# Cross-attention with residual, then a top-two mixture-of-experts feed-forward layer

A Trainium2 kernel in raw Bass, and a series of changes to it. Each change is traced through the code, then its result is given.

The kernel takes 4096 rows as 32 tiles of 128. In a skewed pipeline, turn i works on tiles i + 2 down to i - 6: layer norm, projections, attention, the output projection with gate logits, and the choice and placing of two experts per row. SP and Pool move rows and weights, PE multiplies and transposes into eight PSUM banks, and ACT and DVE empty those banks and, with Pool, split values into high and low parts and do the arithmetic. Placed rows go to `sorted_rows` in DRAM, and a second loop runs 72 slots of 128 rows through the expert weights, after which the two expert results and the residual are summed. Orders between engines rest on named semaphores, most of whose counts are computed from the tile, pair or slot number.

## The inputs

The reference program's inputs, by name, type and shape:

~~~text
x: float32 [64, 64, 256]
ctx_2048: float32 [64, 64, 256]
L0_xattn_q_w: float32 [256, 256]
L0_xattn_q_b: float32 [256]
L0_xattn_k_w: float32 [256, 256]
L0_xattn_k_b: float32 [256]
L0_xattn_v_w: float32 [256, 256]
L0_xattn_v_b: float32 [256]
L0_xattn_k_img_w: float32 [256, 256]
L0_xattn_k_img_b: float32 [256]
L0_xattn_v_img_w: float32 [256, 256]
L0_xattn_v_img_b: float32 [256]
L0_xattn_o_w: float32 [256, 256]
L0_xattn_o_b: float32 [256]
L0_xattn_norm_q_w: float32 [256]
L0_xattn_norm_k_w: float32 [256]
L0_xattn_norm_k_img_w: float32 [256]
L0_ffn_gate_w: float32 [8, 256]
L0_ffn_w1: float32 [8, 352, 256]
L0_ffn_w2: float32 [8, 256, 176]
~~~

## The kernel

This version passes the check below. Parts that the changes do not touch are left out, as marked.

~~~python
from contextlib import ExitStack
import numpy as np
import concourse.bass as bass
from concourse import mybir
ALU = mybir.AluOpType
ACT = mybir.ActivationFunctionType
AX = mybir.AxisListType
F32 = mybir.dt.float32
F32R = mybir.dt.float32r
F16 = mybir.dt.float16
BF16 = mybir.dt.bfloat16
I32 = mybir.dt.int32
U32 = mybir.dt.uint32
P = 128
B, L, D = 64, 64, 256
NH, HD = 16, 16
NE, FI = 8, 176
KC = D // P
NB = P // L
T = B * L
NT = T // P
NPAIR = NH // 2
NQ = NPAIR // KC
KX = D + HD
VW = HD + 1
IMG_LEN = 257
DG = D + NE
assert L <= IMG_LEN
REG = T + P
ROWS = NE * REG + P
ROW = D + 2
NSLOT = 72
RING = 12
YRING = 4
assert NSLOT * P >= 2 * T + NE * (P - 1) - P + 1 and NSLOT % RING == 0 and RING % YRING == 0
EW = 2 * KC * FI + 2 * D
FA, FB = P, FI - P
WS = NE * EW // NT
assert WS * NT == NE * EW
SKEW = 4
LAST = NT + 6
class Tile:
    def __init__(self, j, s):
# ... lines 44 to 49 left out
        self.twins = j * 2 + s // 2
def need(eng, sem, value):
    if isinstance(value, int) and value <= 0:
        return
    eng.wait_ge(sem, value)
def need_alone(eng, passed, sem, value):
    need(eng, sem, value)
    if not isinstance(value, int):
        eng.sem_inc(passed, 1)
def build(nc, x, ctx_t, w_proj, w_out, w_exp, w_gate, bias, norm_q, norm_k, out):
    sorted_rows = nc.dram_tensor("sorted_rows", (ROWS, ROW), F32, kind="Internal").ap()
    expert_out = nc.dram_tensor("expert_out", (2 * T, D), F32, kind="Internal").ap()
# ... lines 62 to 64 left out
def build_in(nc, stack, x, ctx_t, w_proj, w_out, w_exp, w_gate, bias, norm_q, norm_k, out,
             sorted_rows, expert_out):
    def sb(name, shape, dt):
        return stack.enter_context(nc.sbuf_tensor(name, shape, dt))
    def sem(name):
        return stack.enter_context(nc.semaphore(name))
    bank = stack.enter_context(nc.psum_tensor("bank", [P, 8, 512], F32))
# ... lines 72 to 159 left out
    def words(t, pattern):
        return t.rearrange(pattern)
# ... lines 162 to 172 left out
    cum_of = cum_of.rearrange("p (e f) -> p e f", e=NE)
    cum = cum.rearrange("p (a e) -> p a e", a=2)
    tiles_i, count_i, pad_at = tiles_i.bitcast(I32), count_i.bitcast(I32), pad_at.bitcast(I32)
    fin_in = [we[:, n * 4 * D:(n + 1) * 4 * D].bitcast(F32).rearrange("p (k m d) -> p k m d", k=2, m=2)
              for we in (we_h, we_l) for n in range(NT // 4)]
    gate_cols = slice(D, DG)
    count_cols = slice(D, D + 3 * NE)
    mean_cols, fold_cols, o_cols = slice(0, NE), slice(NE, NE + KC * NE), slice(D, DG)
    def flat(t):
        return t.rearrange("p q l -> p (q l)")
    def k_parts(t, part):
        return kp[:, t.par, part].rearrange("p b c q l -> p (c q) b l")
    def q_part(dst, t, g):
        return dst[g * 2 * HD:(g + 1) * 2 * HD, t.par, :, :, g, :].rearrange("p b c l -> p c b l")
    def q_bank(g):
        return kq_bank[g * 2 * HD:(g + 1) * 2 * HD, 0:D].rearrange("p (c b l) -> p c b l", c=KC, b=NB)
# ... lines 189 to 211 left out
    S = {n: sem(n) for n in names}
    pair_names = "tops no_ready gap_ready choice_ready e_gap_ready routed place_ready filled_new place_sel place_sum place_set weight_set1 weight_set2 weight_set3".split()
    R = {n: sem(n) for n in pair_names}
# ... lines 215 to 219 left out
    F = {n: sem(n) for n in names2}
# ... lines 221 to 231 left out
    SETUP_POOL = 21
    SETUP_POOL_FIRST = 6
    SETUP_DVE = 15
    SETUP_DVE_QK = 13
    SETUP_DVE_ONES = 8
    WQK = 2 * KC * D
    def send_pads(eng, first):
        eng.wait_ge(plan, 1)
        for e in range(first, NE, 2):
            at = eng.value_load(pad_at[0:1, e:e + 1], min_val=0, max_val=NE * REG)
            eng.dma_start(sorted_rows[bass.ds(at, P), :], pad_rows[:, :]).then_inc(pads_sent, 16)
    @block.sync
    def _(sp):
# ... lines 245 to 258 left out
        def load_ctx(t):
            need_alone(sp, sp_passed, S["ct_ready"], t.n - 1)
            sp.dma_start(ctx_in[:, t.par, :], ctx_t[bass.ds(t.n * P, P), :]).then_inc(ctx_loaded[t.par], 16)
        def load_weights(t):
            need_alone(sp, sp_passed, S["we_ready"], t.n - 1)
            sp.dma_start(we_f[:, t.par, :], w_exp[bass.ds(t.n * P, P), :]).then_inc(we_loaded[t.par], 16)
        def spread_v(t):
            need_alone(sp, sp_passed, S["v_ready"], t.n + 1)
# ... lines 267 to 274 left out
        sp.dma_start(sorted_rows[NE * REG:ROWS, :], pad_rows[:, :]).then_inc(pads_sent, 16)
        def turn(j, s):
            if Tile(j, s + 2).live:
                load_ctx(Tile(j, s + 2))
            if Tile(j, s + 1).live and (not isinstance(j, int) or j * SKEW + s + 1 >= 2):
                load_weights(Tile(j, s + 1))
            if Tile(j, s).live:
                spread_v(Tile(j, s))
            if isinstance(j, int) and j * SKEW + s == 1:
                sp.dma_start(x1[:, 8:16, :], x_v[:, 8:16, :]).then_inc(x_third, 16)
            if isinstance(j, int) and j * SKEW + s in (3, 5):
                at = 16 if s == 3 else 24
                sp.dma_start(x1[:, at:at + 8, :], x_v[:, at:at + 8, :]).then_inc(x_rest, 16)
        turns_sp(sp, turn)
        send_pads(sp, 0)
        sp.wait_ge(plan, PLAN)
        def row_of(slot):
            return sp.value_load(slot_row[0:1, bass.ds(slot, 1)], min_val=0, max_val=NE * REG)
        def load_slot(r, at):
            sp.dma_start(hs[:, r, :], sorted_rows[bass.ds(at, P), :]).then_inc(hs_loaded[r], 16)
        first_rows = [row_of(r) for r in range(RING)]
        sp.wait_ge(pads_sent, 16 * (NE + 1))
        for s in range(SKEW):
            sp.wait_ge(row_sent[s], 2 * 16 * (NT // SKEW))
        for r, at in enumerate(first_rows):
            load_slot(r, at)
# ... lines 301 to 304 left out
        for r in range(4):
            sp.wait_ge(y_sent[r], 16 * NSLOT // YRING)
        ev = expert_out.rearrange("(k t p) d -> p k t d", k=2, p=P)
        for g in range(NT // 2):
            for k in range(2):
                sp.dma_start(fin_in[g][:, k, :, :], ev[:, k, 2 * g:2 * g + 2, :]).then_inc(fin_loaded[g], 16)
        sp.wait_ge(fin_stored, 16 * (NT // 2))
    @block.gpsimd
    def _(pool):
        done = [0]
        def setup(ins):
            done[0] += 1
            ins.then_inc(pool_setup, 1)
        def after():
            pool.wait_ge(pool_setup, done[0])
        def ctx_lo(t):
            need_alone(pool, pool_passed, S["ct_h_ready"], t.n + 1)
            need_alone(pool, pool_passed, S["k_projected"], t.n - 1)
            src = ctx_in[:, t.par, :].rearrange("p (c n) -> p c n", c=KC)
            pool.tensor_tensor(ct_l[:, t.par, :, :], src, ct_h[:, t.par, :, :].bitcast(F32),
                               ALU.subtract).then_inc(S["ct_ready"], 1)
        def weights_lo(t):
            need_alone(pool, pool_passed, S["we_h_ready"], t.n + 1)
            cols = bass.ds(t.n * WS, WS)
            pool.tensor_tensor(we_l[:, cols], we_f[:, t.par, :], we_h[:, cols].bitcast(F32),
                               ALU.subtract).then_inc(S["we_ready"], 1)
        def inv_sqrt(t, out_, tmp, in_, scale, eps, ready, mid, done_):
            need_alone(pool, pool_passed, ready, t.n + 1)
            pool.tensor_scalar(tmp, in_, scale, eps, ALU.mult, ALU.add).then_inc(mid, 1)
            need_alone(pool, pool_passed, mid, t.n + 1)
            pool.tensor_tensor(out_, tmp, half_neg[:, 0:tmp.shape[1]], ALU.pow).then_inc(done_, 1)
        def ln1(t):
            need_alone(pool, pool_passed, S["xn_ready"], t.n - 1)
            inv_sqrt(t, rstd[:, t.slot, :], veps[:, t.slot, :], mean_var[:, t.par, 1:2], 1.0, 1e-5,
                     S["ln1_mean"], S["ln1_veps"], S["ln1_rstd"])
            need_alone(pool, pool_passed, S["ln1_rstd"], t.n + 1)
            pool.tensor_scalar(shift[:, t.par, :], mean_var[:, t.par, 0:1], rstd[:, t.slot, :], -1.0, ALU.mult, ALU.mult
                               ).then_inc(S["ln1_shift"], 1)
        def qk_rms(t):
            need_alone(pool, pool_passed, S["qn_ready"], t.n - 1)
# ... lines 345 to 348 left out
        def ln2(t):
            need_alone(pool, pool_passed, S["row_ready"], t.n - 1)
            inv_sqrt(t, rstd2[:, t.slot, :], veps2[:, t.par, :], mean_var2[:, t.par, 1:2], 1.0, 1e-5,
                     S["ln2_mean"], S["ln2_veps"], S["ln2_rstd"])
        def weights(a, b, pp):
            need_alone(pool, pool_passed, R["e_gap_ready"], (a.pair + 1) * 2)
            need_alone(pool, pool_passed, S["row2_ready"], b.n + 1)
            w = row[:, :, a.slot:a.slot + 2, D + 1:D + 2].rearrange("p k m d -> p k (m d)")
            pool.tensor_scalar(one_e[:, :], e_gap[:, pp, :], 1.0, 1.0, ALU.mult, ALU.add).then_inc(R["weight_set1"], 1)
            need_alone(pool, pool_passed, R["weight_set1"], a.pair + 1)
            pool.tensor_tensor(w[:, 0, :], one_e[:, :], one_neg[:, :], ALU.pow).then_inc(R["weight_set2"], 1)
            need_alone(pool, pool_passed, R["weight_set2"], a.pair + 1)
            pool.tensor_tensor(w[:, 1, :], e_gap[:, pp, :], w[:, 0, :], ALU.mult).then_inc(R["weight_set3"], 1)
        def send(t):
# ... lines 363 to 368 left out
            for k in range(2):
                pool.indirect_dma_start(
                    sorted_rows, bass.IndirectOffsetOnAxis(ap=place_i[:, t.slot // 2, k, t.par:t.par + 1], axis=0),
                    row[:, k, t.slot, :], None, bounds_check=ROWS - 1, oob_is_err=False
                ).then_inc(row_sent[t.slot], 16)
        def turn(j, s):
            if Tile(j, s + 1).live:
                ctx_lo(Tile(j, s + 1))
            if Tile(j, s + 2).live:
                ln1(Tile(j, s + 2))
            if Tile(j, s).live:
                qk_rms(Tile(j, s))
            if s % 2 == 0 and Tile(j, s - 6).live:
                weights(Tile(j, s - 6), Tile(j, s - 5), (s - 6) // 2 % 2)
            if Tile(j, s - 6).live:
                send(Tile(j, s - 6))
            if Tile(j, s - 3).live:
                ln2(Tile(j, s - 3))
            if Tile(j, s).live:
                weights_lo(Tile(j, s))
# ... lines 389 to 442 left out
    def _(act):
# ... lines 444 to 448 left out
        def ln1_norm(t):
            act.wait_ge(S["ln1_shift"], t.n + 1)
            need(act, S["x_transposed"], t.n - 1)
            act.activation(xn[:, t.par, :], x1[:, t.at, :], ACT.Identity, bias=shift[:, t.par, :],
                           scale=rstd[:, t.slot, :]).then_inc(S["xn_ready"], 1)
        def k_hi(t):
            act.wait_ge(S["k_transposed"], t.n + 1)
# ... lines 456 to 470 left out
        def weights_hi(t):
            act.wait_ge(we_loaded[t.par], (t.twins + 1) * 16)
            act.copy(we_h[:, bass.ds(t.n * WS, WS)], we_f[:, t.par, :]).then_inc(S["we_h_ready"], 1)
        def row_copy(t):
            act.wait_ge(S["row_ready"], t.n + 1)
# ... lines 476 to 508 left out
        def softmax_exp(t):
            act.wait_ge(S["scored"], t.n + 1)
            need(act, S["weighed"], t.n - 1)
            act.activation(probs[:, t.par, :], score_bank, ACT.Exp).then_inc(S["probs_ready"], 1)
# ... lines 513 to 525 left out
        def turn(j, s):
            def tile(lag):
                t = Tile(j, s - lag)
                static = isinstance(j, int)
                t.twins_ok = not static or t.n >= 2
                t.quads_ok = not static or t.n >= 4
                t.at = t.n if static else bass.ds(t.n, 1)
                return t
            if tile(0).live:
                xt_hi(tile(0))
            if tile(1).live:
                k_hi(tile(1))
            if tile(-1).live:
                ln1_norm(tile(-1))
            if tile(-1).live:
                ctx_hi(tile(-1))
            if tile(1).live:
                t = tile(1)
                t.first = isinstance(j, int) and t.n == 0
                q_hi(t)
            if tile(2).live:
                neg_max_rows(tile(2))
            if tile(0).live:
                k_square(tile(0))
            if tile(0).live:
                q_square(tile(0))
            if tile(3).live:
                att_hi(tile(3))
            if tile(0).live:
                v_copy(tile(0))
            if tile(0).live:
                weights_hi(tile(0))
                k_scale(tile(0))
            if tile(4).live:
                row_copy(tile(4))
            if tile(2).live:
                softmax_exp(tile(2))
            if s % 2 == 1 and tile(5).live:
                gap_exp(tile(5), tile(4), (s - 5) // 2 % 2)
        def split_hi(n):
            act.wait_ge(w_loaded[n], 16)
            act.copy(wp_h[:, 2 * n:2 * n + 2, :, 0:D], wp_f[:, n * WQK:(n + 1) * WQK].rearrange(
                "p (m c n) -> p m c n", m=2, c=KC)).then_inc(w_hi_ready, 1)
# ... lines 569 to 586 left out
        def silu(m, p):
            act.wait_ge(F["gate_up"], m + 1)
            need(act, F["act_ready"], m - 1)
            act.activation(silu_g[:, p, :], bank[:, 2 + p, 0:FI], ACT.Silu).then_inc(F["silu_ready"], 1)
# ... lines 591 to 600 left out
        def turn2(j, r, static):
            i = j * RING + r
            if not static or i < NSLOT:
                hst_hi(i, r % 2)
            if not static or 0 <= i - 1 < NSLOT:
                silu(i - 1, (r - 1) % 2)
            if not static or 0 <= i - 2 < NSLOT:
                au_hi(i - 2, r % 2)
            if not static or 0 <= i - 3 < NSLOT:
                m = i - 3
                turnsback = (j * (RING // YRING) + (r - 3) // YRING) * 16
                y_copy(m, (r - 3) % YRING, turnsback if not static or m >= YRING else None, (r - 3) % 2)
        slots(act, turn2)
        ov = out.rearrange("(t p) d -> p t d", p=P)
        for g in range(NT // 2):
            act.wait_ge(fin_sum2, g + 1)
            act.dma_start(ov[:, 2 * g:2 * g + 2, :], fin_in[g][:, 0, :, :]).then_inc(fin_stored, 16)
    @block.vector
    def _(dve):
        done = [0]
        def setup(ins):
            done[0] += 1
            ins.then_inc(dve_setup, 1)
        def after():
            dve.wait_ge(dve_setup, done[0])
# ... lines 626 to 638 left out
        def centre_gate():
            dve.wait_ge(gate_w_loaded, 16)
            dve.wait_ge(mean_ready, 1)
            dve.tensor_tensor(gate_c[:, :, :], gate_w, mo_bank[:, mean_cols].unsqueeze(1).to_broadcast([P, KC, NE]),
                              ALU.subtract).then_inc(gate_centred, 1)
            dve.wait_ge(gate_centred, 1)
            for c in range(KC):
# ... lines 646 to 648 left out
        def split_gate(m, w):
            setup(dve.tensor_copy(wp_h[:, m, :, gate_cols], w))
            after()
            setup(dve.tensor_tensor(wp_l[:, m, :, gate_cols], w, wp_h[:, m, :, gate_cols].bitcast(F32), ALU.subtract))
        def fold_gate():
            dve.wait_ge(fold_ready, 1)
            o_gate, o_hl = mo_bank[0:2, o_cols], bias_hl[0:2, 3, gate_cols]
            dve.tensor_scalar(gate_o[:, :], o_gate, zero_one[:, 1:2], None, ALU.mult).then_inc(gate_done, 1)
            dve.tensor_copy(o_hl, o_gate).then_inc(gate_done, 1)
            fold = mo_bank[:, fold_cols].rearrange("p (c e) -> p c e", c=KC)
            dve.tensor_copy(wp_h[:, 3, :, gate_cols], fold).then_inc(gate_done, 1)
            dve.wait_ge(gate_done, 3)
            dve.scalar_tensor_tensor(o_hl, o_hl.bitcast(F32), zero_one[:, 0:1], gate_o[:, :], ALU.mult, ALU.add
                                     ).then_inc(gate_done, 1)
            dve.tensor_tensor(wp_l[:, 3, :, gate_cols], fold, wp_h[:, 3, :, gate_cols].bitcast(F32), ALU.subtract
                              ).then_inc(gate_done, 1)
        def split_lo(n):
            dve.wait_ge(w_hi_ready, n + 1)
# ... lines 667 to 675 left out
        def join_norms():
            dve.wait_ge(norms_loaded, 32)
            setup(dve.scalar_tensor_tensor(qk_norm[:, :], qk_norm[:, :], HD ** -0.5, k_norm, ALU.mult, ALU.mult))
        def ln1_stats(t, loaded):
            if loaded is not None:
                dve.wait_ge(loaded, 32 if loaded is x_rest else 16)
            dve.bn_stats(stats[:, t.par, :], x1[:, t.at, :]).then_inc(S["ln1_stats"], 1)
        def ln1_mean(t):
            need(dve, S["xn_ready"], t.n - 1)
            need_alone(dve, dve_passed, S["ln1_stats"], t.n + 1)
            dve.bn_aggr(mean_var[:, t.par, :], stats[:, t.par, :]).then_inc(S["ln1_mean"], 1)
        def xt_lo(t):
            dve.wait_ge(S["xt_h_ready"], t.n + 1)
            need(dve, S["projected"], t.n - 1)
            dve.tensor_tensor(xt_l[:, t.par, :, :], tr_bank[:, 0:D].rearrange("p (c n) -> p c n", c=KC),
                              xt_h[:, t.par, :, :].bitcast(F32), ALU.subtract).then_inc(S["xt_l_ready"], 1)
        def k_lo(t):
            dve.wait_ge(S["k_h_ready"], t.n + 1)
            need(dve, S["scored"], t.n - 1)
            dve.tensor_tensor(k_parts(t, 1), kq_bank.rearrange("p (x b l) -> p x b l", b=NB, l=L), k_parts(t, 0), ALU.subtract).then_inc(S["k_l_ready"], 1)
        def q_lo(t):
            dve.wait_ge(S["q_h_ready"], NQ * t.n + NQ)
# ... lines 698 to 726 left out
        def att_lo(t):
            dve.wait_ge(S["at_h_ready"], t.n + 1)
            need(dve, S["o_projected"], t.n - 1)
            dve.tensor_tensor(at_l[:, t.par, :, :], av_bank[:, 0:D].rearrange("p (c n) -> p c n", c=KC),
                              at_h[:, t.par, :, :].bitcast(F32), ALU.subtract).then_inc(S["at_l_ready"], 1)
        def q_scale(t):
            dve.wait_ge(S["qk_rstd"], t.n + 1)
            need(dve, S["q_transposed"], t.n)
            dve.scalar_tensor_tensor(qn, qp_bank[:, 0:D], r_qk[:, t.par, 0:1], qk_norm[:, :], ALU.mult, ALU.mult).then_inc(S["qn_ready"], 1)
        def gate_of_x(t):
            dve.wait_ge(S["q_squared"], t.n + 1)
            dve.tensor_scalar(x_gate[:, t.slot, :], qp_bank[:, gate_cols], veps[:, t.slot, :], rstd[:, t.slot, :],
                              ALU.mult, ALU.mult).then_inc(S["x_gate_ready"], 1)
        def residual(t):
            dve.wait_ge(S["o_projected"], t.n + 1)
            dve.tensor_tensor(x1[:, t.at, :], mo_bank[:, 0:D], x1[:, t.at, :], ALU.add).then_inc(S["x1_ready"], 1)
            dve.tensor_tensor(logit[:, t.par, :], mo_bank[:, gate_cols], x_gate[:, t.slot, :], ALU.add
                              ).then_inc(S["logit_ready"], 1)
            need_alone(dve, dve_passed, S["x1_ready"], t.n + 1)
            dve.bn_stats(stats2[:, t.par, :], x1[:, t.at, :]).then_inc(S["ln2_stats"], 1)
            need(dve, S["row_ready"], t.n - 1)
            need_alone(dve, dve_passed, S["ln2_stats"], t.n + 1)
            dve.bn_aggr(mean_var2[:, t.par, :], stats2[:, t.par, :]).then_inc(S["ln2_mean"], 1)
        def ln2_norm(t):
            dve.wait_ge(S["ln2_rstd"], t.n + 1)
            if t.quads_ok:
                dve.wait_ge(row_sent[t.slot], t.quad * 32)
            dve.tensor_scalar(row[:, 0, t.slot, 0:D], x1[:, t.at, :], mean_var2[:, t.par, 0:1], rstd2[:, t.slot, :],
                              ALU.subtract, ALU.mult).then_inc(S["row_ready"], 1)
        def choose(a, b, pp):
            if a.first:
# ... lines 758 to 762 left out
            for m in range(2):
                dve.max_index(top8_no[:, m, :], top8[:, m, :], logit[:, m, :]).then_inc(R["no_ready"], 1)
            dve.tensor_tensor(gap[:, pp, :], top8[:, :, 1], top8[:, :, 0], ALU.subtract).then_inc(R["gap_ready"], 1)
            dve.wait_ge(R["no_ready"], a.pair * 3 + 2)
            dve.tensor_copy(top_no[:, :, :], top8_no[:, :, 0:2]).then_inc(R["no_ready"], 1)
            dve.wait_ge(R["no_ready"], a.pair * 3 + 3)
            for k in range(2):
                dve.tensor_tensor(chosen[:, pp, k, :, :], expert_no[:, :].unsqueeze(1).to_broadcast([P, 2, NE]),
                                  top_no[:, :, k:k + 1].to_broadcast([P, 2, NE]), ALU.is_equal
                                  ).then_inc(R["choice_ready"], 1)
            dve.wait_ge(R["choice_ready"], a.pair * 3 + 2)
            dve.tensor_tensor(chosen_b[:, pp, :, :], chosen[:, pp, 0, :, :], chosen[:, pp, 1, :, :], ALU.add
                              ).then_inc(R["choice_ready"], 1)
        def route(a, b, pp):
            dve.wait_ge(R["routed"], a.pair + 1)
            counts = tr_bank[:, count_cols]
            dve.tensor_tensor(place[:, :, :], counts[:, 0:2 * NE].rearrange("p (m e) -> p m e", m=2),
                              filled[:, :].unsqueeze(1).to_broadcast([P, 2, NE]), ALU.add
                              ).then_inc(R["place_ready"], 1)
            dve.wait_ge(R["place_ready"], a.pair + 1)
            dve.tensor_tensor(filled[:, :], filled[:, :], counts[:, 2 * NE:3 * NE], ALU.add
                              ).then_inc(R["filled_new"], 1)
            dve.tensor_tensor(place_of[:, :, :, :], chosen[:, pp, :, :, :],
                              place[:, :, :].unsqueeze(1).to_broadcast([P, 2, 2, NE]), ALU.mult
                              ).then_inc(R["place_sel"], 1)
            dve.wait_ge(R["place_sel"], a.pair + 1)
            dve.tensor_reduce(place_f[:, :, :], place_of[:, :, :, :], AX.X, ALU.add).then_inc(R["place_sum"], 1)
            dve.wait_ge(R["place_sum"], a.pair + 1)
            if a.sent is not None:
                dve.wait_ge(row_sent[a.slot], a.sent)
                dve.wait_ge(row_sent[b.slot], a.sent)
            dve.tensor_copy(place_i[:, pp, :, :], place_f[:, :, :]).then_inc(R["place_set"], 1)
        def turn(j, s):
            def tile(lag):
                t = Tile(j, s - lag)
                static = isinstance(j, int)
                t.twins_ok = not static or t.n >= 2
                t.quads_ok = not static or t.n >= 4
                t.at = t.n if static else bass.ds(t.n, 1)
                t.sent = t.quad * 32 if t.quads_ok else None
                return t
            ahead = tile(-2) if tile(-2).live else None
            if tile(0).live:
                xt_lo(tile(0))
            if isinstance(j, int) and j == s == 0:
                rest_of_setup()
            if tile(1).live:
                k_lo(tile(1))
            if tile(2).live:
                find_max(tile(2))
            if ahead:
                n = j * SKEW + s + 2 if isinstance(j, int) else None
                ln1_stats(ahead, {2: x_second, 8: x_third, 9: x_rest}.get(n))
            if tile(2).live:
                neg_max_hi(tile(2))
            if tile(3).live:
                invert_sums(tile(3))
            if tile(2).live:
                neg_max_lo(tile(2))
            if tile(3).live:
                normalise(tile(3))
            if ahead:
                ln1_mean(ahead)
            if tile(1).live:
                q_lo(tile(1))
            if tile(4).live:
                ln2_norm(tile(4))
            if tile(3).live:
                att_lo(tile(3))
            if s % 2 == 1 and tile(5).live:
                route(tile(5), tile(4), (s - 5) // 2 % 2)
            if isinstance(j, int) and j == s == 0:
                fold_gate()
            if tile(0).live:
                gate_of_x(tile(0))
                q_scale(tile(0))
            if tile(3).live:
                residual(tile(3))
            if s % 2 == 0 and tile(4).live:
                a = tile(4)
                a.first = isinstance(j, int) and a.n == 0
                choose(a, tile(3), (s - 4) // 2 % 2)
# ... lines 845 to 858 left out
        steps = [0]
        def step(ins):
            steps[0] += 1
            ins.then_inc(plan, 1)
        def stepped():
            dve.wait_ge(plan, steps[0])
        dve.wait_ge(R["filled_new"], NT // 2)
        step(dve.tensor_copy(pad_at[:, :], filled[0:1, :]))
        dve.wait_ge(S["weighed"], NT)
        step(dve.memset(act_u[:, :, FI:2 * P], 0.0))
        step(dve.scalar_tensor_tensor(count_i[:, :], filled[0:1, :], float(P - 1), region_no[:, :],
# ... lines 870 to 895 left out
        def hst_lo(m, p):
            dve.wait_ge(F["h2_h_ready"], m + 1)
            need(dve, F["gate_up"], m - 1)
            dve.tensor_tensor(hst_l[:, p, :, :], bank[:, p, 0:D].rearrange("p (c n) -> p c n", c=KC),
                              hst_h[:, p, :, :].bitcast(F32), ALU.subtract).then_inc(F["h2_l_ready"], 1)
        def gate_mult(m, p, r):
            dve.wait_ge(F["silu_ready"], m + 1)
            need(dve, F["act_transposed"], m - 1)
            dve.scalar_tensor_tensor(act_u[:, p, 0:FI], silu_g[:, p, :], hs[:, r, D + 1:D + 2], bank[:, 2 + p, FI:2 * FI],
                                     ALU.mult, ALU.mult).then_inc(F["act_ready"], 1)
        def au_lo(m, p):
            dve.wait_ge(F["au_h_ready"], m + 1)
            need(dve, F["y_done"], m - 1)
            dve.tensor_tensor(au_l[:, p, :, :], bank[:, 4 + p, 0:2 * P].rearrange("p (n m) -> p n m", n=2),
                              au_h[:, p, :, :].bitcast(F32), ALU.subtract).then_inc(F["au_l_ready"], 1)
        def turn2(j, r, static):
            i = j * RING + r
            if not static or i < NSLOT:
                hst_lo(i, r % 2)
            if not static or 0 <= i - 1 < NSLOT:
                gate_mult(i - 1, (r - 1) % 2, (r - 1) % RING)
            if not static or 0 <= i - 2 < NSLOT:
                au_lo(i - 2, r % 2)
        slots(dve, turn2)
        for g in range(NT // 2):
            dve.wait_ge(fin_loaded[g], 32)
            v = fin_in[g][:, 0, :, :]
            dve.tensor_tensor(v, v, fin_in[g][:, 1, :, :], ALU.add).then_inc(fin_sum1, 1)
            dve.wait_ge(fin_sum1, g + 1)
            dve.tensor_tensor(v, v, x1[:, 2 * g:2 * g + 2, :], ALU.add).then_inc(fin_sum2, 1)
    @block.tensor
    def _(pe):
        pe.wait_ge(pool_setup, SETUP_POOL_FIRST)
        QM, KM, VM, OM = range(4)
        def three(dst, a_h, a_l, b_h, b_l, start, stop):
            pe.matmul(dst, a_h, b_h, start=start, stop=False)
            pe.matmul(dst, a_h, b_l, start=False, stop=False)
            return pe.matmul(dst, a_l, b_h, start=False, stop=stop)
        def project(dst, a_h, a_l, m, cols):
            for c in range(KC):
                three(dst, a_h[:, c, :], a_l[:, c, :], wp_h[:, m, c, 0:cols], wp_l[:, m, c, 0:cols], c == 0, False)
            return pe.matmul(dst, ones_row[:, :], bias_hl[:, m, 0:cols], start=False, stop=True)
        def tr_x(t):
            pe.wait_ge(S["xn_ready"], t.n + 1)
            need(pe, S["xt_l_ready"], t.n)
            if t.slot % 2 == 0:
                need(pe, R["filled_new"], t.pair - 2)
                need(pe, R["place_ready"], t.pair - 2)
            for c in range(KC):
                ins = pe.transpose(tr_bank[:, c * P:(c + 1) * P], xn[:, t.par, c * P:(c + 1) * P], ident[:, :])
            ins.then_inc(S["x_transposed"], 1)
        def tr_k(t):
            pe.wait_ge(S["kn_ready"], t.n + 1)
            need(pe, S["q_l_ready"], NQ * t.n)
            for c in range(KC):
                for q in range(2):
                    at = (c * 2 + q) * P
                    ins = pe.transpose(kq_bank[:, at:at + P], kn[:, t.par, q * D + c * P:q * D + (c + 1) * P], ident[:, :])
            ins.then_inc(S["k_transposed"], 1)
        def tr_q(t):
            pe.wait_ge(S["qn_ready"], t.n + 1)
            pe.wait_ge(S["k_l_ready"], t.n + 1)
            for c in range(KC):
                ins = pe.transpose(kq_bank[:, c * P:(c + 1) * P], qn[:, c * P:(c + 1) * P], ident[:, :])
            ins.then_inc(S["q_transposed"], 1)
        def score_max(t):
            pe.wait_ge(S["k_h_ready"], t.n + 1)
# ... lines 963 to 966 left out
            for b in range(NB):
                for c in range(KC):
                    for gh in range(NQ // 2):
                        at = ((b * KC + c) * NQ // 2 + gh) * P
                        ins = pe.matmul(score_bank[:, at:at + P], flat(qp_h[:, t.par, b, c, 2 * gh:2 * gh + 2, :]),
                                        flat(kp[:, t.par, 0, b, c, :, :]), start=True, stop=True)
            ins.then_inc(S["max_scored"], 1)
        def weigh(t):
            pe.wait_ge(S["probs_ready"], t.n + 1)
            pe.wait_ge(v_spread[t.par], (t.twins + 1) * 64)
            need(pe, S["at_l_ready"], t.n)
            for b in range(NB):
                for g in range(NPAIR):
                    at = (b * NPAIR + g) * L
                    ins = pe.matmul(av_bank[b * L:(b + 1) * L, g * 2 * VW:(g + 1) * 2 * VW],
                                    probs[:, t.par, at:at + L],
                                    v_bd[:, t.par, b, :, g * VW:(g + 1) * VW], start=True, stop=True)
            ins.then_inc(S["weighed"], 1)
        def project_kv(t):
            pe.wait_ge(S["ct_ready"], t.n + 1)
# ... lines 987 to 990 left out
            project(kv_bank[:, 0:2 * D].rearrange("p (m d) -> p m d", m=2), ct_h[:, t.par], ct_l[:, t.par],
                    slice(KM, VM + 1), D).then_inc(S["k_projected"], 1)
        def project_q(t):
            need(pe, S["qn_ready"], t.n)
# ... lines 995 to 997 left out
            pe.wait_ge(S["xt_h_ready"], t.n + 1)
            pe.wait_ge(S["xt_l_ready"], t.n + 1)
            project(qp_bank[:, 0:DG], xt_h[:, t.par], xt_l[:, t.par], QM, DG).then_inc(S["projected"], 1)
        def tr_max(t):
            pe.wait_ge(S["neg_max_ready"], t.n + 1)
            need(pe, S["x1_ready"], t.n - 1)
            need(pe, S["logit_ready"], t.n - 1)
            if t.first:
                pe.wait_ge(gate_done, 5)
            pe.transpose(mo_bank[:, 0:P // 2].bitcast(BF16), neg_max[:, t.par, :], ident_b[:, :]
                         ).then_inc(S["neg_max_transposed"], 1)
        def tr_att(t):
            pe.wait_ge(S["att_ready"], t.n + 1)
            for c in range(KC):
                ins = pe.transpose(av_bank[:, c * P:(c + 1) * P],
                                   att[:, t.par, c * 8:(c + 1) * 8, :].rearrange("p h d -> p (h d)"), ident[:, :])
            ins.then_inc(S["att_transposed"], 1)
        def score(t):
            pe.wait_ge(S["neg_max_t_ready"], t.n + 1)
# ... lines 1017 to 1019 left out
            for b in range(NB):
                for c in range(KC):
# ... lines 1022 to 1027 left out
                    for gh in range(NQ // 2):
                        ins = pe.matmul(dst[:, gh * P:(gh + 1) * P], head_of[:, (b * KC + c) * NQ // 2 + gh, :],
                                        neg_max_t[:, t.par, :], start=False, stop=gh == NQ // 2 - 1)
            ins.then_inc(S["scored"], 1)
        def project_out(t):
            pe.wait_ge(S["at_h_ready"], t.n + 1)
            pe.wait_ge(S["at_l_ready"], t.n + 1)
            if t.max_read is not None:
                pe.wait_ge(S["neg_max_t_ready"], t.max_read)
            project(mo_bank[:, 0:DG], at_h[:, t.par], at_l[:, t.par], OM, DG).then_inc(S["o_projected"], 1)
        def gate_mean():
            pe.wait_ge(gate_w_loaded, 16)
            pe.wait_ge(dve_setup, SETUP_DVE_ONES)
            for c in range(KC):
                ins = pe.matmul(mo_bank[:, mean_cols], ones_row_f[:, :], gate_w[:, c, :], start=c == 0, stop=c == KC - 1)
            ins.then_inc(mean_ready, 1)
        def gate_fold():
            pe.wait_ge(wo_loaded, 16)
            pe.wait_ge(gate_centred, 1 + KC)
            fold = mo_bank[:, fold_cols]
            for c in range(KC):
                for n in range(KC):
                    pe.matmul(fold[:, c * NE:(c + 1) * NE], wo_in[:, n, c * P:(c + 1) * P], gate_c[:, n, :],
                              start=n == 0, stop=n == KC - 1)
            for n in range(KC):
                ins = pe.matmul(mo_bank[:, o_cols], ones_row_f[:, :], gate_b[:, n, :], start=n == 0, stop=n == KC - 1)
            ins.then_inc(fold_ready, 1)
        def count_rows(pair, pp, first):
            pe.wait_ge(R["choice_ready"], pair * 3 + 3)
            if not first:
                pe.wait_ge(R["filled_new"], pair)
                pe.wait_ge(R["place_ready"], pair)
            a, b = chosen_b[:, pp, 0, :], chosen_b[:, pp, 1, :]
            c = tr_bank[:, count_cols]
            pe.matmul(c[:, 0:NE], below[:, :], a, start=True, stop=True)
            pe.matmul(c[:, NE:2 * NE], below[:, :], b, start=True, stop=False)
            pe.matmul(c[:, NE:2 * NE], ones_b[:, :], a, start=False, stop=True)
            pe.matmul(c[:, 2 * NE:3 * NE], ones_b[:, :], a, start=True, stop=False)
            pe.matmul(c[:, 2 * NE:3 * NE], ones_b[:, :], b, start=False, stop=True).then_inc(R["routed"], 1)
        def turn(j, s):
            static = isinstance(j, int)
            i = j * SKEW + s
            def tile(lag):
                return Tile(j, s - lag)
            def seen(value):
                return min(value, NT) if static else value
            if tile(0).live:
                tr_x(tile(0))
            if tile(1).live:
                tr_k(tile(1))
            if tile(2).live:
                t = tile(2)
                t.first = static and i == 2
                score_max(t)
            if tile(3).live:
                weigh(tile(3))
            if tile(1).live:
                tr_q(tile(1))
            if tile(0).live:
                t = tile(0)
                t.first = static and i == 0
                for project_next in (project_q, project_kv) if t.first else (project_kv, project_q):
                    project_next(t)
            if static and i == 0:
                gate_fold()
            if tile(2).live:
                t = tile(2)
                t.first = static and i == 2
                tr_max(t)
            if s % 2 == 1 and tile(5).live:
                count_rows(tile(5).pair, (s - 5) // 2 % 2, static and i == 5)
            if tile(3).live:
                tr_att(tile(3))
            if tile(2).live:
                score(tile(2))
            if tile(3).live:
                t = tile(3)
                t.max_read = seen(i - 1)
                project_out(t)
        gate_mean()
        turns_sp(pe, turn)
        def tr_hs(m, p, j, r):
            pe.wait_ge(hs_loaded[r], (j + 1) * 16)
            for c in range(KC):
                ins = pe.transpose(bank[:, p, c * P:(c + 1) * P], hs[:, r, c * P:(c + 1) * P], ident[:, :])
            ins.then_inc(F["h2_transposed"], 1)
        def weights_of(m):
            return pe.value_load(slot_w[0:1, bass.ds(m, 1)], min_val=0, max_val=(NE - 1) * EW)
        def gate_up(m, p, w):
            pe.wait_ge(F["h2_l_ready"], m + 1)
            for c in range(KC):
                w_h, w_l = (t[:, c * 2 * FI:][:, bass.ds(w, 2 * FI)] for t in (we_h, we_l))
                ins = three(bank[:, 2 + p, 0:2 * FI], hst_h[:, p, c, :], hst_l[:, p, c, :], w_h, w_l, c == 0, c == KC - 1)
            ins.then_inc(F["gate_up"], 1)
        def tr_act(m, p):
            pe.wait_ge(F["act_ready"], m + 1)
            pe.transpose(bank[:, 4 + p, 0:P], act_u[:, p, 0:P], ident[:, :])
            pe.transpose(bank[:, 4 + p, P:2 * P], act_u[:, p, P:2 * P], ident[:, :]).then_inc(F["act_transposed"], 1)
        def down(m, p, w, last):
            pe.wait_ge(F["au_l_ready"], m + 1)
            if last:
                pe.wait_ge(F["y_ready"], m - 1)
            for n in range(2):
                w_h, w_l = (t[:, 2 * KC * FI + n * D:][:, bass.ds(w, D)] for t in (we_h, we_l))
                ins = three(bank[:, 6 + p, 0:D], au_h[:, p, n, :], au_l[:, p, n, :], w_h, w_l, n == 0, n == 1)
            ins.then_inc(F["y_done"], 1)
        pe.wait_ge(plan, PLAN)
        pe.wait_ge(S["we_ready"], NT)
        pe.wait_ge(S["x_gate_ready"], NT)
        pe.wait_ge(S["logit_ready"], NT)
        pe.wait_ge(R["filled_new"], NT // 2)
        found = {}
        def turn2(j, r, static):
            i = j * RING + r
            gates = not static or 0 <= i - 1 < NSLOT
            if gates:
                found[r] = weights_of(i - 1)
            if not static or i < NSLOT:
                tr_hs(i, r % 2, j, r)
            if gates:
                gate_up(i - 1, (r - 1) % 2, found[r])
            if not static or 0 <= i - 2 < NSLOT:
                tr_act(i - 2, r % 2)
            if not static or 0 <= i - 3 < NSLOT:
                down(i - 3, (r - 3) % 2, found[r - 2] if r >= 2 else weights_of(i - 3), not gates)
        slots(pe, turn2)
PLAN = 15
def turns_sp(eng, turn):
    first, last = 2, NT // SKEW - 1
    for j in range(first):
        for s in range(SKEW):
            turn(j, s)
    with eng.Fori(first, last) as j:
        for s in range(SKEW):
            turn(j, s)
    for i in range(last * SKEW, LAST):
        turn(i // SKEW, i % SKEW)
def slots(eng, turn):
    for r in range(RING):
        turn(0, r, True)
    with eng.Fori(1, NSLOT // RING) as j:
        for r in range(RING):
            turn(j, r, False)
    for r in range(3):
        turn(NSLOT // RING, r, True)
def kernel(**inputs):
    import concourse.bacc as bacc
    from concourse.bass_utils import run_bass_kernel_spmd
    def get(name):
        return np.ascontiguousarray(inputs[name])
    def weight(name):
        return get(name).T.reshape(KC, P, D).transpose(1, 0, 2)
    v_order = np.arange(D).reshape(NPAIR, 2, HD).transpose(1, 0, 2).reshape(D)
    w_v = weight("L0_xattn_v_img_w")[:, :, v_order]
    w_proj = np.stack([weight("L0_xattn_q_w"), weight("L0_xattn_k_img_w"), w_v, weight("L0_xattn_o_w")], 1)
    bias = np.concatenate([get("L0_xattn_q_b"), get("L0_xattn_k_img_b"), get("L0_xattn_v_img_b")[v_order],
                           get("L0_xattn_o_b")])
    w1 = get("L0_ffn_w1").reshape(NE, 2 * FI, KC, P).transpose(3, 0, 2, 1).reshape(P, NE, KC * 2 * FI)
    w2 = get("L0_ffn_w2").transpose(2, 0, 1)
    w2b = np.zeros((P, NE, D), w2.dtype)
    w2b[:FB] = w2[FA:]
    w_exp = np.concatenate([w1, w2[:FA], w2b], 2).reshape(P, NT, WS).transpose(1, 0, 2).reshape(NT * P, WS)
    ctx_t = get("ctx_2048").reshape(NT, P, KC, P).transpose(0, 3, 2, 1).reshape(NT * P, KC * P)
    w_gate = get("L0_ffn_gate_w").T.reshape(KC, P, NE).transpose(1, 0, 2).reshape(P, KC * NE)
    w_gate = np.concatenate([w_gate, get("L0_xattn_o_b").reshape(KC, P).T], 1)
    w_out = get("L0_xattn_o_w").reshape(KC, P, D).transpose(1, 0, 2).reshape(P, KC * D)
    arrays = {
        "x": get("x").reshape(T, D),
        "ctx_t": ctx_t,
        "w_proj": w_proj.reshape(P, 4 * KC * D),
        "w_out": w_out,
        "w_exp": w_exp,
        "w_gate": w_gate,
        "bias": np.stack([bias, bias]),
        "norm_q": get("L0_xattn_norm_q_w"),
        "norm_k": get("L0_xattn_norm_k_img_w"),
    }
    arrays = {n: np.ascontiguousarray(a) for n, a in arrays.items()}
    nc = bacc.Bacc("TRN2", target_bir_lowering=False, num_devices=1)
    args = [nc.dram_tensor(n, a.shape, mybir.dt.from_np(a.dtype), kind="ExternalInput").ap()
            for n, a in arrays.items()]
    out = nc.dram_tensor("out", (T, D), F32, kind="ExternalOutput").ap()
    build(nc, *args, out)
    r = run_bass_kernel_spmd(nc, [arrays], core_ids=[0])
    return r.results[0]["out"].reshape(B, L, D)
~~~

## The check

Each version is built for the chip and then run in the instruction-level simulator with its race detector on. The run must end, and the outputs must be finite and agree with the reference within bounds. A version can fail by a data race (a PSUM bank conflict among them), a semaphore race, a deadlock, NaN or inf, wrong values, a read of memory that it has not written, or a refusal by the build. The simulator fills memory that was never written with NaN and refuses most reads of bytes that still belong to an earlier tile.

## Change 1, to the kernel above

~~~diff
--- before.py
+++ after.py
@@ -176,8 +176,8 @@
     fin_in = [we[:, n * 4 * D:(n + 1) * 4 * D].bitcast(F32).rearrange("p (k m d) -> p k m d", k=2, m=2)
               for we in (we_h, we_l) for n in range(NT // 4)]
     gate_cols = slice(D, DG)
-    count_cols = slice(D, D + 3 * NE)
-    mean_cols, fold_cols, o_cols = slice(0, NE), slice(NE, NE + KC * NE), slice(D, DG)
+    count_cols = slice(320, 320 + 3 * NE)
+    mean_cols, fold_cols, o_cols = slice(352, 352 + NE), slice(368, 368 + KC * NE), slice(392, 392 + NE)
     def flat(t):
         return t.rearrange("p q l -> p (q l)")
     def k_parts(t, part):
@@ -319,7 +319,7 @@
             pool.wait_ge(pool_setup, done[0])
         def ctx_lo(t):
             need_alone(pool, pool_passed, S["ct_h_ready"], t.n + 1)
-            need_alone(pool, pool_passed, S["k_projected"], t.n - 1)
+            need_alone(pool, pool_passed, S["projected"], t.n - 1)
             src = ctx_in[:, t.par, :].rearrange("p (c n) -> p c n", c=KC)
             pool.tensor_tensor(ct_l[:, t.par, :, :], src, ct_h[:, t.par, :, :].bitcast(F32),
                                ALU.subtract).then_inc(S["ct_ready"], 1)
@@ -335,7 +335,7 @@
             pool.tensor_tensor(out_, tmp, half_neg[:, 0:tmp.shape[1]], ALU.pow).then_inc(done_, 1)
         def ln1(t):
             need_alone(pool, pool_passed, S["xn_ready"], t.n - 1)
-            inv_sqrt(t, rstd[:, t.slot, :], veps[:, t.slot, :], mean_var[:, t.par, 1:2], 1.0, 1e-5,
+            inv_sqrt(t, rstd[:, t.slot, :], veps[:, t.par, :], mean_var[:, t.par, 1:2], 1.0, 1e-5,
                      S["ln1_mean"], S["ln1_veps"], S["ln1_rstd"])
             need_alone(pool, pool_passed, S["ln1_rstd"], t.n + 1)
             pool.tensor_scalar(shift[:, t.par, :], mean_var[:, t.par, 0:1], rstd[:, t.slot, :], -1.0, ALU.mult, ALU.mult
~~~

The change moves the count, mean, fold and `o_cols` columns, lets `ctx_lo` wait on `projected` instead of `k_projected`, and indexes `veps` in `ln1` by `t.par`. Two things are to be checked: whether `projected` at `t.n - 1` implies that `project_kv` has finished with the `ct_l` half being rewritten, and whether `gate_of_x` finds its own tile's value in `veps[:, t.slot, :]`.

`ctx_lo(t)` rewrites the `ct_l` half that `project_kv` of tile `t.n - 2` reads, and `project_q` raises `projected`. From tile 1 on, PE issues `project_kv` first, and MATMULs complete in program order by the Trainium skill's TensorE page, so the count covers it. For tile 0 `t.first` reverses the two, so `projected` at 1 does not by itself cover `project_kv` of tile 0. The `ctx_lo` concerned, tile 2's, stands in Pool's turn 1.

`gate_of_x` reads `veps[:, t.slot, :]`, one of four slots, while `ln1` now fills only 0 and 1. Slots 2 and 3 stay unfilled, which `gate_of_x` reaches in DVE's turn 2.

Turn 0 comes before both. There Pool's `ln1` for tile 2 writes slot 0 once `S["ln1_mean"]` is at 3. DVE raises that count in `ln1_mean(ahead)`, ahead of `gate_of_x(tile(0))` in the same turn. `gate_of_x` waits only for `q_squared` at 1, so nothing orders its read of slot 0 with Pool's overwrite, and tile 0's gate can be scaled by tile 2's variance.

Verdict: it fails with a data race.

Result: the version failed with a data race.

~~~text
RaceCondition: Single-core race (core 0)
READ(veps) without proper synchronization with prior op WRITE(veps) which is Pool instruction #37, but this READ is only synchronized with Pool instructions through #23.
Prior Instruction I-911 :  PL TensorScalarPtr wait:S[ln1_mean]>=3 out=[dt.float32@veps_set:[[4, 128], [1, 1]]] in=[dt.float32@mean_var_set+1:[[4, 128], [1, 1]], 1, 0.00001] op0=AluOpType.mult reverse0=False op1=AluOpType.add reverse1=False apply_transpose=False is_tensor_scalar_addr=False is_scalar_tensor_tensor=False is_tensor_tensor_scan=False negate_second_output=False  update:S[ln1_veps]++1
[cut]
~~~

## Change 2, to the kernel above

~~~diff
--- before.py
+++ after.py
@@ -176,8 +176,8 @@
     fin_in = [we[:, n * 4 * D:(n + 1) * 4 * D].bitcast(F32).rearrange("p (k m d) -> p k m d", k=2, m=2)
               for we in (we_h, we_l) for n in range(NT // 4)]
     gate_cols = slice(D, DG)
-    count_cols = slice(D, D + 3 * NE)
-    mean_cols, fold_cols, o_cols = slice(0, NE), slice(NE, NE + KC * NE), slice(D, DG)
+    count_cols = slice(320, 320 + 3 * NE)
+    mean_cols, fold_cols, o_cols = slice(352, 352 + NE), slice(368, 368 + KC * NE), slice(392, 392 + NE)
     def flat(t):
         return t.rearrange("p q l -> p (q l)")
     def k_parts(t, part):
@@ -1001,9 +1001,6 @@
         def tr_max(t):
             pe.wait_ge(S["neg_max_ready"], t.n + 1)
             need(pe, S["x1_ready"], t.n - 1)
-            need(pe, S["logit_ready"], t.n - 1)
-            if t.first:
-                pe.wait_ge(gate_done, 5)
             pe.transpose(mo_bank[:, 0:P // 2].bitcast(BF16), neg_max[:, t.par, :], ident_b[:, :]
                          ).then_inc(S["neg_max_transposed"], 1)
         def tr_att(t):
@@ -1034,6 +1031,9 @@
             pe.wait_ge(S["at_l_ready"], t.n + 1)
             if t.max_read is not None:
                 pe.wait_ge(S["neg_max_t_ready"], t.max_read)
+            need(pe, S["logit_ready"], t.n)
+            if t.first:
+                pe.wait_ge(gate_done, 5)
             project(mo_bank[:, 0:DG], at_h[:, t.par], at_l[:, t.par], OM, DG).then_inc(S["o_projected"], 1)
         def gate_mean():
             pe.wait_ge(gate_w_loaded, 16)
@@ -1091,9 +1091,7 @@
             if static and i == 0:
                 gate_fold()
             if tile(2).live:
-                t = tile(2)
-                t.first = static and i == 2
-                tr_max(t)
+                tr_max(tile(2))
             if s % 2 == 1 and tile(5).live:
                 count_rows(tile(5).pair, (s - 5) // 2 % 2, static and i == 5)
             if tile(3).live:
@@ -1103,6 +1101,7 @@
             if tile(3).live:
                 t = tile(3)
                 t.max_read = seen(i - 1)
+                t.first = static and i == 3
                 project_out(t)
         gate_mean()
         turns_sp(pe, turn)
~~~

The change moves the count, mean, fold and `o_cols` columns, and moves the waits on `logit_ready` and `gate_done` from `tr_max` to `project_out`. Two things are to be checked: whether `tr_max` writes no `mo_bank` column that `fold_gate` or `residual` has still to read, and whether `project_out` overwrites `gate_cols` only after `residual` has read the previous tile's logits.

`tr_max` writes `mo_bank[:, 0:P // 2]`, columns 0 to 63. `fold_gate` reads 368 to 383 and 392 to 399, and the logits lie in 256 to 263. A 2-byte transpose clears written bits across the bank but leaves other columns' data. The projection in columns 0 to 63 is guarded by `need(pe, S["x1_ready"], t.n - 1)`. As to the bank, the maxima for turn i come from `find_max`, `neg_max_hi` and `neg_max_lo` in DVE's turn i. On that strict FIFO they follow `fold_gate` of turn 0 and the whole `residual` of turn i - 1, so `neg_max_ready` puts `tr_max` behind those reads.

`project_out` writes columns 0 to 263. It waits for `logit_ready` at `t.n`, raised by the instruction in `residual` that reads `gate_cols`, so tiles 0 to `t.n - 1` have been read. Except for tile 31, `tr_max` waited for the same count earlier in the same turn before the change; the `residual` that raises it stands one turn back, so no circle forms. Tile 0's call, in turn 3, waits for `gate_done` at 5, and `fold_gate` increments it five times, the last after `wp_l[:, 3, :, gate_cols]`.

Verdict: it passes the check.

Result: the version passed the check.

## Change 3, on top of change 2

~~~diff
--- before.py
+++ after.py
@@ -734,7 +734,7 @@
             need(dve, S["q_transposed"], t.n)
             dve.scalar_tensor_tensor(qn, qp_bank[:, 0:D], r_qk[:, t.par, 0:1], qk_norm[:, :], ALU.mult, ALU.mult).then_inc(S["qn_ready"], 1)
         def gate_of_x(t):
-            dve.wait_ge(S["q_squared"], t.n + 1)
+            dve.wait_ge(S["projected"], t.n + 1)
             dve.tensor_scalar(x_gate[:, t.slot, :], qp_bank[:, gate_cols], veps[:, t.slot, :], rstd[:, t.slot, :],
                               ALU.mult, ALU.mult).then_inc(S["x_gate_ready"], 1)
         def residual(t):
@@ -775,7 +775,7 @@
                               ).then_inc(R["choice_ready"], 1)
         def route(a, b, pp):
             dve.wait_ge(R["routed"], a.pair + 1)
-            counts = tr_bank[:, count_cols]
+            counts = mo_bank[:, count_cols]
             dve.tensor_tensor(place[:, :, :], counts[:, 0:2 * NE].rearrange("p (m e) -> p m e", m=2),
                               filled[:, :].unsqueeze(1).to_broadcast([P, 2, NE]), ALU.add
                               ).then_inc(R["place_ready"], 1)
@@ -938,9 +938,6 @@
         def tr_x(t):
             pe.wait_ge(S["xn_ready"], t.n + 1)
             need(pe, S["xt_l_ready"], t.n)
-            if t.slot % 2 == 0:
-                need(pe, R["filled_new"], t.pair - 2)
-                need(pe, R["place_ready"], t.pair - 2)
             for c in range(KC):
                 ins = pe.transpose(tr_bank[:, c * P:(c + 1) * P], xn[:, t.par, c * P:(c + 1) * P], ident[:, :])
             ins.then_inc(S["x_transposed"], 1)
@@ -1058,7 +1055,7 @@
                 pe.wait_ge(R["filled_new"], pair)
                 pe.wait_ge(R["place_ready"], pair)
             a, b = chosen_b[:, pp, 0, :], chosen_b[:, pp, 1, :]
-            c = tr_bank[:, count_cols]
+            c = mo_bank[:, count_cols]
             pe.matmul(c[:, 0:NE], below[:, :], a, start=True, stop=True)
             pe.matmul(c[:, NE:2 * NE], below[:, :], b, start=True, stop=False)
             pe.matmul(c[:, NE:2 * NE], ones_b[:, :], a, start=False, stop=True)
~~~

The change moves the counts of `count_rows` and `route` to `mo_bank`, drops two waits from `tr_x`, and makes `gate_of_x` wait on `projected` instead of `q_squared`. Two things are to be checked: whether the counts in `mo_bank` stay intact, beside `tr_max` and `project_out`, until `route` has read them, and whether `projected` suffices for the read of `qp_bank` in `gate_of_x` beside `q_square`.

In `mo_bank` the counts take columns 320 to 343, `tr_max` columns 0 to 63 and `project_out` columns 0 to 263, so neither overlaps the counts, and a start flag clears only written bits. The bank is shared without order, though. `count_rows` follows `tr_max` on PE with no wait for `neg_max_t_ready`, and `project_out` waits for `at_l_ready`, which DVE raises ahead of `route`, but not for `place_ready`. Both clashes need `tile(5)` to be live with s odd, so they begin in turn 5.

`project_q` writes `qp_bank[:, 0:DG]`, 264 fp32 columns of one 512-column bank, and raises `projected`. ACT's `q_square(tile(0))`, by its name, squares the queries, which `q_scale` takes from columns 0 to 255; its completion is `q_squared`. `gate_of_x` reads columns 256 to 263 of the same bank and all 128 partitions.

With `projected` at 1 in turn 0, both readers are released by one increment. DVE's preceding waits, `fold_ready` from PE and `gate_done` from DVE itself, say nothing of ACT's `q_square`. Two engines may not access one bank and quadrant together, reads included, so DVE and ACT collide at tile 0, five turns before the counts.

Verdict: it fails with a data race.

Result: the version failed with a data race.

~~~text
PsumBankConflict: PSUM bank conflict (core 0): DVE READ(bank) and the earlier Activation READ(bank) both use PSUM bank 1, partitions 0-31, and nothing orders them: the earlier instruction is Activation instruction #11 and engine DVE is only synchronized with Activation instructions through #7. Two engines may not access one 2048-byte PSUM bank within the same 32-partition quadrant at the same time, reads included and whether or not their bytes overlap (here partitions 0-127 on Activation and 0-127 on DVE): the bank is one single-ported RAM per partition and the hardware does not arbitrate. On trn2 the NEFF runs to completion and NRT reports TRAINIUM_NC_ERROR_TYPE_PSUM_COLLISION (NRT_EXEC_COMPLETED_WITH_ERR, code 1004), a colliding read can return corrupted data and a colliding Activation or DVE write is mostly dropped; measured for every pairing of a PE write, an Activation read or write and a DVE read or write in one block, clean across quadrants and across banks. Order the two with a semaphore wait, or put them on different banks. (neuron-cc's scheduler fences such pairs, in a pass concourse does not run; Tile serializes the accesses to each PSUM bank.)
[cut]
~~~

## Change 4, to the kernel above

~~~diff
--- before.py
+++ after.py
@@ -176,8 +176,8 @@
     fin_in = [we[:, n * 4 * D:(n + 1) * 4 * D].bitcast(F32).rearrange("p (k m d) -> p k m d", k=2, m=2)
               for we in (we_h, we_l) for n in range(NT // 4)]
     gate_cols = slice(D, DG)
-    count_cols = slice(D, D + 3 * NE)
-    mean_cols, fold_cols, o_cols = slice(0, NE), slice(NE, NE + KC * NE), slice(D, DG)
+    count_cols = slice(320, 320 + 3 * NE)
+    mean_cols, fold_cols, o_cols = slice(352, 352 + NE), slice(368, 368 + KC * NE), slice(392, 392 + NE)
     def flat(t):
         return t.rearrange("p q l -> p (q l)")
     def k_parts(t, part):
~~~

The change moves `count_cols`, `mean_cols`, `fold_cols` and `o_cols` to separate ranges from column 320 upward. Two things are to be checked: whether the new ranges lie inside `tr_bank` and `mo_bank` and apart from every other live column there, and whether `route`, `centre_gate` and `fold_gate` read exactly the columns that `count_rows`, `gate_mean` and `gate_fold` write.

`bank` has 512 fp32 columns per bank. The new ranges are 320 to 343 for the counts, 352 to 359 for the mean, 368 to 383 for the fold and 392 to 399 for `o_cols`. In `tr_bank`, `tr_x` writes columns 0 to 255. In `mo_bank`, `tr_max` writes 0 to 63 and `project_out` 0 to 263, logits included. The new ranges are apart from these and from one another and end below 512. Each start flag clears written bits over the whole bank, but `count_rows`, `gate_mean` and `gate_fold` finish one accumulation group before they start the next.

Writers and readers use the same names. `count_rows` fills 0 to 7, 8 to 15 and 16 to 23 of `tr_bank[:, count_cols]`; `route` takes `counts[:, 0:2 * NE]` and `counts[:, 2 * NE:3 * NE]` after `routed`. `centre_gate` reads `mo_bank[:, mean_cols]` after `mean_ready`. `gate_fold` writes two blocks of eight in `fold_cols` and eight columns in `o_cols`, and `fold_gate` reads those 16 and 8 after `fold_ready`. `gate_cols` is untouched, and so are the waits that guard both banks: `filled_new` and `place_ready` in `tr_x`, `gate_done` at 5 in `tr_max`.

Verdict: it passes the check.

Result: the version passed the check.
